# Finer-grained hand-offs in the last SwiGLU chunk, the down-projection start and the convolution tail, with a reordered Vector step and a split final store

A Trainium2 kernel in raw Bass, reviewed for correctness before it was run.

## The reference

~~~python
import numpy as np
import jax
import jax.numpy as jnp
def _softmax(x, axis=-1):
    return jax.nn.softmax(x, axis=axis)
def _gelu(x):
    return jax.nn.gelu(x, approximate=True)
def _silu(x):
    return jax.nn.silu(x)
def _sigmoid(x):
    return jax.nn.sigmoid(x)
def _layernorm(x, axis=-1, eps=1e-05):
    m = jnp.mean(x, axis=axis, keepdims=True)
    v = jnp.var(x, axis=axis, keepdims=True)
    return (x - m) / jnp.sqrt(v + eps)
def _scatter_add(tgt, idx, src, axis=0):
    return tgt.at[idx].add(src)
def _segment_sum(src, seg, n):
    return jax.ops.segment_sum(src, seg, n)
kernel_name = 'mk_cond_resid_d2_seqx_r8_608aa7'
def setup_inputs(seed: int=0):
    np.random.seed(seed)
    _w = jnp.asarray
    def _rec_inputs():
        import jax
        import jax.numpy as jnp
        _rk = jax.random.key(seed)
        x = 7.22e-05 + 1 * jax.random.normal(jax.random.fold_in(_rk, 1), (32, 32, 512), jnp.float32)
        _lenS = 32 - jax.random.randint(jax.random.fold_in(_rk, 7), (32,), 0, max(1, 32 // 4) + 1, jnp.int32)
        _lenS2 = 32 - jax.random.randint(jax.random.fold_in(_rk, 8), (32,), 0, max(1, 32 // 4) + 1, jnp.int32)
        itok_B_2_6 = jax.random.randint(jax.random.fold_in(_rk, 11), (32,), 2, 7, jnp.int32)
        itok_B_8_3872 = jax.random.randint(jax.random.fold_in(_rk, 12), (32,), 8, 3873, jnp.int32)
        return (x, itok_B_2_6, itok_B_8_3872)
    x, itok_B_2_6, itok_B_8_3872 = _rec_inputs()
    def _L0_cond_setup():
        import jax, jax.numpy as jnp
        import numpy as np
        B, N, H, F = (4, 64, 512, 1376)
        L, R, RANK = (1, 16, 16)
        SCALE = 0.5
        key = jax.random.key(seed)
        ks = jax.random.split(key, 12)
        nrm = lambda k, shape, fan: jax.random.normal(k, shape, jnp.float32) * fan ** (-0.5)
        inp = {'x': jax.random.normal(ks[0], (B, N, H), jnp.float32), 'W_gate': nrm(ks[1], (F, H), H), 'W_up': nrm(ks[2], (F, H), H), 'W_down': nrm(ks[3], (H, F), F), 'A_gate': nrm(ks[4], (L, R, RANK, H), H), 'B_gate': nrm(ks[5], (L, R, F, RANK), RANK), 'A_up': nrm(ks[6], (L, R, RANK, H), H), 'B_up': nrm(ks[7], (L, R, F, RANK), RANK), 'A_down': nrm(ks[8], (L, R, RANK, F), F), 'B_down': nrm(ks[9], (L, R, H, RANK), RANK), 'lora_indices': jax.random.randint(ks[10], (B,), 0, R), 'layer_idx': 0}
        return inp
    _L0_cond_all = _L0_cond_setup()
    _L0_cond_in = {k: v for k, v in _L0_cond_all.items() if k in ('W_gate', 'W_up', 'W_down', 'A_gate', 'B_gate', 'A_up', 'B_up', 'A_down', 'B_down')}
    del _L0_cond_all
    def _L1_cond_setup():
        import math
        import jax, jax.numpy as jnp
        import numpy as np
        H, N, B, L = (32, 64, 16, 512)
        DT_MIN, DT_MAX = (0.001, 0.1)
        def _get_kernel(log_dt, C, log_A_real, A_imag, length):
            Cc = C[..., 0] + 1j * C[..., 1]
            dt = jnp.exp(log_dt)
            A = -jnp.exp(log_A_real) + 1j * A_imag
            dtA = A * dt[:, None]
            P = dtA[:, :, None] * jnp.arange(length, dtype=jnp.float32)
            Cs = Cc * (jnp.exp(dtA) - 1.0) / A
            K = 2.0 * jnp.einsum('hn,hnl->hl', Cs, jnp.exp(P)).real
            return K
        key = jax.random.key(seed)
        ks = jax.random.split(key, 6)
        u = jax.random.normal(ks[0], (B, H, L), dtype=jnp.float32)
        length = jax.random.randint(ks[1], (B,), 0, L)
        log_dt = jax.random.uniform(ks[2], (H,), dtype=jnp.float32) * (math.log(DT_MAX) - math.log(DT_MIN)) + math.log(DT_MIN)
        C = jax.random.normal(ks[3], (H, N, 2), dtype=jnp.float32)
        log_A_real = jnp.log(0.5 * jnp.ones((H, N), dtype=jnp.float32))
        A_imag = math.pi * jnp.broadcast_to(jnp.arange(N, dtype=jnp.float32), (H, N))
        D = jax.random.normal(ks[4], (H,), dtype=jnp.float32)
        return {'u': u, 'length': length, 'log_dt': log_dt, 'C': C, 'log_A_real': log_A_real, 'A_imag': A_imag, 'D': D}
    _L1_cond_all = _L1_cond_setup()
    _L1_cond_in = {k: v for k, v in _L1_cond_all.items() if k in ('log_dt', 'C', 'log_A_real', 'A_imag', 'D')}
    del _L1_cond_all
    return {'x': x, 'itok_B_2_6': itok_B_2_6, 'itok_B_8_3872': itok_B_8_3872, 'L0_cond_W_gate': _L0_cond_in['W_gate'], 'L0_cond_W_up': _L0_cond_in['W_up'], 'L0_cond_W_down': _L0_cond_in['W_down'], 'L0_cond_A_gate': _L0_cond_in['A_gate'], 'L0_cond_B_gate': _L0_cond_in['B_gate'], 'L0_cond_A_up': _L0_cond_in['A_up'], 'L0_cond_B_up': _L0_cond_in['B_up'], 'L0_cond_A_down': _L0_cond_in['A_down'], 'L0_cond_B_down': _L0_cond_in['B_down'], 'L1_cond_log_dt': _L1_cond_in['log_dt'], 'L1_cond_C': _L1_cond_in['C'], 'L1_cond_log_A_real': _L1_cond_in['log_A_real'], 'L1_cond_A_imag': _L1_cond_in['A_imag'], 'L1_cond_D': _L1_cond_in['D']}
def reference(x, itok_B_2_6, itok_B_8_3872, L0_cond_W_gate, L0_cond_W_up, L0_cond_W_down, L0_cond_A_gate, L0_cond_B_gate, L0_cond_A_up, L0_cond_B_up, L0_cond_A_down, L0_cond_B_down, L1_cond_log_dt, L1_cond_C, L1_cond_log_A_real, L1_cond_A_imag, L1_cond_D):
    import jax
    import jax.numpy as jnp
    def _L0_cond_ref(x, W_gate, W_up, W_down, A_gate, B_gate, A_up, B_up, A_down, B_down, lora_indices, layer_idx):
        import jax, jax.numpy as jnp
        import numpy as np
        B, N, H, F = (4, 64, 512, 1376)
        L, R, RANK = (1, 16, 16)
        SCALE = 0.5
        def lora_add(base, inp, A, B):
            Ab = A[layer_idx][lora_indices]
            Bb = B[layer_idx][lora_indices]
            t = jnp.einsum('bri,bni->bnr', Ab, inp)
            return base + jnp.einsum('bor,bnr->bno', Bb, t) * SCALE
        gate = lora_add(jnp.einsum('bnh,fh->bnf', x, W_gate), x, A_gate, B_gate)
        up = lora_add(jnp.einsum('bnh,fh->bnf', x, W_up), x, A_up, B_up)
        act = jax.nn.silu(gate) * up
        down = lora_add(jnp.einsum('bnf,hf->bnh', act, W_down), act, A_down, B_down)
        return down
    def _L1_cond_ref(u, length, log_dt, C, log_A_real, A_imag, D):
        import math
        import jax, jax.numpy as jnp
        import numpy as np
        H, N, B, L = (32, 64, 16, 512)
        DT_MIN, DT_MAX = (0.001, 0.1)
        def _get_kernel(log_dt, C, log_A_real, A_imag, length):
            Cc = C[..., 0] + 1j * C[..., 1]
            dt = jnp.exp(log_dt)
            A = -jnp.exp(log_A_real) + 1j * A_imag
            dtA = A * dt[:, None]
            P = dtA[:, :, None] * jnp.arange(length, dtype=jnp.float32)
            Cs = Cc * (jnp.exp(dtA) - 1.0) / A
            K = 2.0 * jnp.einsum('hn,hnl->hl', Cs, jnp.exp(P)).real
            return K
        Bq, Hq, Lq = u.shape
        mask = (jnp.arange(Lq) < length[:, None]).astype(u.dtype)
        u_m = u * mask[:, None, :]
        kernel = _get_kernel(log_dt, C, log_A_real, A_imag, Lq)
        n = 2 * Lq
        k_f = jnp.fft.rfft(kernel, n=n)
        u_f = jnp.fft.rfft(u_m, n=n)
        y = jnp.fft.irfft(u_f * k_f, n=n)[..., :Lq]
        y = y + u_m * D[:, None]
        return y * mask[:, None, :]
    x = x + _L0_cond_ref(x, L0_cond_W_gate, L0_cond_W_up, L0_cond_W_down, L0_cond_A_gate, L0_cond_B_gate, L0_cond_A_up, L0_cond_B_up, L0_cond_A_down, L0_cond_B_down, itok_B_2_6, 0)
    x = x + _L1_cond_ref(x, itok_B_8_3872, L1_cond_log_dt, L1_cond_C, L1_cond_log_A_real, L1_cond_A_imag, L1_cond_D)
    return x
_drawn_inputs = setup_inputs
def setup_inputs(seed=0):
    import zlib
    import numpy as np
    out = dict(_drawn_inputs(seed))
    spreads = {'L1_cond_log_A_real': (-0.6931471824645996, 0.2)}
    factors = {}
    for name, (base, spread) in spreads.items():
        noise = np.random.default_rng([zlib.crc32(name.encode()), seed]).standard_normal(out[name].shape)
        drawn = base * np.exp(spread * noise) if base else spread * noise
        out[name] = jnp.asarray(drawn.astype(out[name].dtype))
    for name, factor in factors.items():
        out[name] = (out[name] * factor).astype(out[name].dtype)
    return out
~~~

## The kernel before

This version passed the check below.

Parts that the change does not touch are left out, as marked.

~~~python
import math
from contextlib import ExitStack
import numpy as np
import concourse.bass as bass
from concourse import mybir
from concourse.alu_op_type import AluOpType as ALU
F32 = mybir.dt.float32
F32R = mybir.dt.float32r
I32 = mybir.dt.int32
ACT = mybir.ActivationFunctionType
P = 128
NB, NN, H, F = 32, 32, 512, 1376
WARM = 3
WD_FIRST = 3
RANK, NAD = 16, 16
LORA_SCALE = 0.5
FC = -(-F // P)
KC = H // P
GB = P // RANK
NG = NB // GB
GT = GB * NN
TOK = NB * NN
HT = TOK // 2
NPART = (FC + 1) // 2
MODES = 64
PB = 2
LA, LJ = 16, 32
PAD = P
QN = 4
NQ = 4
SBUF0 = 16512
C_J, C_PHE, C_PHU, C_PHV, C_RANK, C_BLOCK, C_POS = 0, 32, 34, 36, 38, 39, 47
NCONST = C_POS + KC
LOG2E = 1.0 / math.log(2.0)
LN2_HI, LN2_LO = 0.693145751953125, 1.42860676533018518e-06
INV_2PI = 1.0 / (2.0 * math.pi)
PI2_1 = 6.28125
PI2_2 = 2.0 * math.pi - PI2_1
PI_IN = 3.1415925
ROUND = 1.5 * 2.0 ** 23
def constants():
    c = np.zeros((P, NCONST), np.float32)
    p = np.arange(P)
    imag = p // MODES
    c[:, C_J:C_J + LJ] = np.arange(LJ)
    for col, turns in ((C_PHE, (0.25, 0.0)), (C_PHU, (0.25, 0.5)), (C_PHV, (0.0, 0.25))):
        c[:, col] = np.array(turns)[imag]
        c[:, col + 1] = np.array(turns)[imag] * 2.0 * math.pi
    c[:, C_RANK] = p % RANK
    c[:, C_BLOCK:C_BLOCK + GB] = LORA_SCALE * (p[:, None] // RANK == np.arange(GB))
    c[:, C_POS:C_POS + KC] = (P - 1 - p[:, None]) + P * np.arange(KC)
    return c
def program(nc, x_t, x_rev, w_gu, w_d, a_gu, a_d, b_gu, b_d, idx_row, ints, params, skip, consts, out):
    ctx = ExitStack()
    with ctx:
        def sem(name):
            return ctx.enter_context(nc.semaphore(name))
        def at(name, kib, shape, dt=F32):
            return nc.alloc_sbuf_tensor_at(name, shape, dt, offset=SBUF0 + int(kib * 1024))
        ctx.enter_context(nc.sbuf_tensor("slab", [P, (207 * 1024) // 4], F32))
        b_raw = at("b_raw", 0, [P, NPART, NG, 2 * 2 * P])
        x_raw = at("x_raw", 16, [P, KC, TOK])
        agu_raw = at("agu_raw", 32, [P, NB, RANK, 2 * KC])
        ad_raw = at("ad_raw", 0, [P, NB, FC * RANK])
        ad_rows = [at(f"ad_rows{s}", 24 + 4 * s, [P, NB * RANK]) for s in range(2)]
        toep = [at(f"toep{q}", 8 * q, [P, QN, H]) for q in range(NQ)]
        b_hi = [at(f"b_hi{s}", 56 - 8 * s, [P, NG, 2 * P], F32R) for s in range(2)]
        b_lo = [at(f"b_lo{s}", 60 - 8 * s, [P, NG, 2 * P], F32R) for s in range(2)]
        w_hi = [at(f"w_hi{s}", 64 + 8 * s, [P, 2 * KC, P], F32R) for s in range(2)]
        w_lo = [at(f"w_lo{s}", 68 + 8 * s, [P, 2 * KC, P], F32R) for s in range(2)]
        w_raw = [at(f"w_raw{s}", 80 + 4 * s, [P, 2 * KC, P]) for s in range(2)]
        ha_hi = [at("ha_hi0", 72, [P, HT], F32R), at("ha_hi1", 56, [P, HT], F32R)]
        ha_lo = [at("ha_lo0", 76, [P, HT], F32R), at("ha_lo1", 60, [P, HT], F32R)]
        hs = [at(f"hs{s}", 80 + 4 * s, [P, 2, HT]) for s in range(2)]
        hb_hi = [at(f"hb_hi{s}", 64 + 4 * s, [P, HT], F32R) for s in range(2)]
        hb_lo = [at(f"hb_lo{s}", 66 + 4 * s, [P, HT], F32R) for s in range(2)]
        wd_raw = at("wd_raw", 32, [P, FC, H])
        trev = [at(f"trev{s}", 130 + 8 * s, [P, QN, H]) for s in range(2)]
        conv_tmp = [at(f"conv_tmp{s}", 80 + 2 * s, [P, QN, KC * NB]) for s in range(2)]
        t_mask = at("t_mask", 88, [P, 2, TOK])
        silu = [at(f"silu{s}", 88 + 4 * s, [P, TOK]) for s in range(2)]
        td_mask = at("td_mask", 88, [P, TOK])
        k_sb = at("k_sb", 92, [P, NN // 4, LA])
        ssm_e = at("ssm_e", 96, [P, NN, LJ])
        ssm_g = at("ssm_g", 100, [P, NN, LA])
        hid = at("hid", 102, [P, 2, FC * HT])
        ang = at("ang", 134, [P, NN * LJ])
        turn = at("turn", 138, [P, NN * LJ])
        amp = at("amp", 142, [P, NN * LJ])
        x1 = at("x1", 102, [P, NN, KC, NB])
        x_hi = at("x_hi", 146, [P, KC, TOK], F32R)
        x_lo = at("x_lo", 162, [P, KC, TOK], F32R)
        td_hi = at("td_hi", 146, [P, TOK], F32R)
        td_lo = at("td_lo", 150, [P, TOK], F32R)
# ... lines 95 to 118 left out
        banks = ctx.enter_context(nc.psum_tensor("banks", [P, 8, HT], F32))
        k_pad = nc.dram_tensor("k_pad", (NN, PAD + H), F32, kind="Internal").ap()
# ... lines 121 to 190 left out
        def by_k(w, k0, k1):
            return w[:].rearrange("p (g k) f -> p g k f", k=KC)[:, :, k0:k1, :]
        def spread(ap, dims):
            return bass.AP(tensor=ap.tensor, offset=ap.offset, ap=[list(ap.ap[0])] + dims)
        names = ("are dt x_ k_ r_ p_ s_ ai cr ci ar th r1 ra ea tnh sh sn em cm zre zim den rden "
# ... lines 196 to 206 left out
        def _(sp):
            def load_toeplitz(q, turn_):
                first = k_pad[0:1, 0:1]
                src = bass.AP(tensor=first.tensor, offset=(turn_ * NQ + q) * QN * (PAD + H) + PAD - (P - 1),
                              ap=[[1, P], [PAD + H, QN], [1, H]])
                sp.dma_start(toep[q][:], src).then_inc(d_t[q], 16)
            sp.dma_start(by_k(w_raw[0], 0, 1), by_k(w_gu[0], 0, 1)).then_inc(d_first, 16)
            sp.dma_start(x_raw[:, 0, 0:HT], x_t[:, 0, 0:HT]).then_inc(d_x_first, 16)
            sp.dma_start(x_raw[:, 0, HT:TOK], x_t[:, 0, HT:TOK]).then_inc(d_x[0], 16)
            sp.dma_start(idx_sb[:], idx_row).then_inc(d_idx, 16)
            sp.dma_start(by_k(w_raw[0], 1, KC), by_k(w_gu[0], 1, KC)).then_inc(d_w[0], 16)
# ... lines 218 to 220 left out
            def gather_a(batches):
# ... lines 222 to 224 left out
                for b, ad in zip(range(batches.start, batches.stop), ads):
                    sp.dma_start(agu_raw[:, b:b + 1, :, :].rearrange("p b r c -> p b (r c)"),
                                 a_gu[bass.ds(ad, 1), :, :].rearrange("o p c -> p o c")).then_inc(d_agu[b // GB], 16)
            gather_a(slice(0, GB))
            sp.dma_start(ints_sb[:], ints).then_inc(d_ints, 16)
# ... lines 230 to 235 left out
            def load_w(j, s):
                sp.wait_ge(wh_done, j - 1)
                sp.wait_ge(wl_done, j - 1)
                sp.dma_start(w_raw[s][:], w_gu[bass.ds(j, 1)].rearrange("o p c f -> p (o c) f")).then_inc(d_w[s], 16)
            with sp.Fori(0, 3) as i:
                load_w(2 * i + 2, 0)
# ... lines 242 to 245 left out
            with sp.Fori(0, NG) as g:
# ... lines 247 to 249 left out
                for i, ad in enumerate(ads):
                    sp.dma_start(ad_raw[:, bass.ds(g * GB + i, 1), :],
                                 a_d[bass.ds(ad, 1), :, :].rearrange("o p c -> p o c")).then_inc(d_ad, 16)
            load_w(9, 1)
            load_w(10, 0)
            sp.wait_ge(bh_done, FC)
            sp.wait_ge(bl_done, FC)
            sp.wait_ge(gu_done, FC - 1)
            sp.dma_start(wd_raw[:, 0:WD_FIRST, :], w_d[:, 0:WD_FIRST, :]).then_inc(d_wd[0], 16)
            sp.dma_start(wd_raw[:, WD_FIRST:FC, :], w_d[:, WD_FIRST:FC, :]).then_inc(d_wd[1], 16)
            sp.wait_ge(gu_done, FC)
            sp.dma_start(x_res[:], x_rev).then_inc(d_xres, 16)
            sp.wait_ge(zeros_ready, 1)
            sp.dma_start(k_pad[:, 0:PAD], zeros[:]).then_inc(d_kpad, 16)
            sp.wait_ge(k_ready, 1)
            for t in range(4):
                sp.dma_start(k_pad[t * 8:(t + 1) * 8, PAD:PAD + H].rearrange("h (j a) -> j h a", a=LA),
                             k_sb[t * LJ:(t + 1) * LJ]).then_inc(d_kpad, 16)
            sp.wait_ge(d_kpad, 16 * 5)
            sp.wait_ge(down_used, FC)
            for q in range(NQ):
                load_toeplitz(q, 0)
            for q in range(NQ):
                sp.wait_ge(rev_done, q + 1)
                load_toeplitz(q, 1)
            for t in range(2 * NQ):
                sp.wait_ge(out_ready, t + 1)
                sp.dma_start(out[:, t * QN:(t + 1) * QN, :],
                             x1[:, t * QN:(t + 1) * QN, :, :].rearrange("p n c b -> p n (c b)")).then_inc(d_out, 16)
            sp.wait_ge(d_out, 16 * 2 * NQ)
        @block.gpsimd
        def _(pool):
            chain = [0]
            def link(ins):
                chain[0] += 1
                ins.then_inc(pool_chain, 1)
                pool.wait_ge(pool_chain, chain[0])
            def gather_part(part):
                for g in range(NG):
                    nc.gpsimd.indirect_dma_start(
                        out=b_raw[:, part, g, :], out_offset=None, in_=b_gu,
                        in_offset=bass.IndirectOffsetOnAxis(ap=rows[:, part, g:g + 1], axis=0)).then_inc(d_b, 16)
            def split_w(j, s):
                pool.wait_ge(wh_done, j + 1)
                if not (isinstance(j, int) and j < 2):
# ... lines 295 to 297 left out
            pool.wait_ge(d_idx, 16)
            for batches in (slice(GB, 2 * GB), slice(NB - GB, NB - GB // 2)):
                _, ads = nc.values_load_multi_w_load_instructions(
                    idx_sb[0:1, batches], engines=[mybir.EngineType.Pool], min_val=0, max_val=NAD - 1,
                    skip_runtime_bounds_check_because="an adaptor's index")
                for b, ad in zip(range(batches.start, batches.stop), ads):
                    nc.gpsimd.dma_start(agu_raw[:, b:b + 1, :, :].rearrange("p b r c -> p b (r c)"),
                                        a_gu[bass.ds(ad, 1), :, :].rearrange("o p c -> p o c")
                                        ).then_inc(d_agu[1] if b < 2 * GB else d_agu_pool, 16)
            pool.wait_ge(idx_ready, 1)
            pool.wait_ge(d_agu[NG - 1], 8 * GB)
# ... lines 309 to 322 left out
            nc.gpsimd.tensor_tensor(
                amp[:].rearrange("p (h j) -> p h j", j=LJ), spread(small("ars"), [[1, NN], [0, LJ]]),
                spread(cst[:, C_J:C_J + LJ], [[0, NN], [1, LJ]]), ALU.mult).then_inc(s_ampin, 1)
            nc.gpsimd.tensor_tensor(
                amp_g[:].rearrange("p (h a) -> p h a", a=LA), spread(small("ar"), [[1, NN], [0, LA]]),
                spread(cst[:, C_J:C_J + LA], [[0, NN], [1, LA]]), ALU.mult).then_inc(s_ampin, 1)
            split_w(4, 0)
            pool.wait_ge(s_amp, 1)
# ... lines 331 to 359 left out
            split_wd(0, 0, 0)
            pool.wait_ge(gu_done, FC)
            for g in range(NG):
                nc.gpsimd.indirect_dma_start(
                    out=bd_raw[:, g, :], out_offset=None, in_=b_d,
                    in_offset=bass.IndirectOffsetOnAxis(ap=rows[:, NPART, g:g + 1], axis=0)).then_inc(d_bd, 16)
            for j in range(1, 5):
                split_wd(j, j, j % 2)
# ... lines 368 to 375 left out
        def _(act):
# ... lines 377 to 384 left out
            def split_b(pair, s):
                act.wait_ge(d_b, 64 * (pair + 1))
                if not (isinstance(pair, int) and pair == 0):
                    act.wait_ge(gu_done, 2 * pair + s - 1)
                nc.scalar.copy(b_hi[s][:], b_raw[:, bass.ds(pair, 1), :, s * 2 * P:(s + 1) * 2 * P].rearrange(
                    "p o g c -> p (o g) c")).then_inc(bh_done, 1)
            def make_silu(j, s):
                act.wait_ge(gu_done, j + 1)
                if not (isinstance(j, int) and j < 2):
                    act.wait_ge(hid_done, j - 1)
                nc.scalar.activation(silu[s][:], banks[:, 4 * s:4 * s + 2, :].rearrange("p h t -> p (h t)"),
                                     ACT.Silu).then_inc(silu_done, 1)
            def split_x(k):
                act.wait_ge(d_x[k], 16)
# ... lines 399 to 401 left out
            act.wait_ge(d_x_first, 16)
            nc.scalar.copy(x_hi[:, 0, 0:HT], x_raw[:, 0, 0:HT]).then_inc(first_hi, 1)
            act.wait_ge(d_x[0], 16)
            nc.scalar.copy(x_hi[:, 0, HT:TOK], x_raw[:, 0, HT:TOK]).then_inc(xh_done, 1)
            act.wait_ge(d_w[0], 16)
            nc.scalar.copy(by_k(w_hi[0], 1, KC), by_k(w_raw[0], 1, KC)).then_inc(wh_done, 1)
# ... lines 408 to 454 left out
            def split_wd(u, j, s):
# ... lines 456 to 459 left out
                else:
                    act.wait_ge(down_used, u - 1)
                nc.scalar.copy(wd_hi[s][:], wd_raw[:, bass.ds(j, 1), :].rearrange("p o c -> p (o c)")).then_inc(wdh_done, 1)
            def copy_ad(j, s):
                if isinstance(j, int) and j < 2:
                    act.wait_ge(d_ad, 16 * NB)
                    act.wait_ge(bl_done, 8)
                    act.wait_ge(bh_done, 8)
                else:
                    act.wait_ge(down_used, j - 1)
                nc.scalar.copy(ad_rows[s][:].rearrange("p (b r) -> p b r", r=RANK),
                               ad_raw[:, :, bass.ds(j * RANK, RANK)]).then_inc(ad_done, 1)
            def split_ha(j, s):
                if isinstance(j, int) and j == 0:
                    act.wait_ge(w_used, 10)
                elif isinstance(j, int) and j == 1:
                    act.wait_ge(gu_done, FC)
                else:
                    act.wait_ge(down_used, j - 1)
                act.wait_ge(hid_done, j + 1)
                nc.scalar.copy(ha_hi[s][:], hid[:, 0, bass.ds(j * HT, HT)]).then_inc(hh_done, 1)
            def split_a(j, s):
                copy_ad(j, s)
                split_ha(j, s)
                split_wd(j, j, s)
            split_a(0, 0)
            make_silu(10, 0)
            for j in range(1, 5):
                split_a(j, j % 2)
            act.wait_ge(d_bd, 16 * NG)
            for g in range(NG):
                nc.scalar.copy(bd_hi[:, g, :], bd_raw[:, g, :]).then_inc(bdh_done, 1)
                split_a(5 + g, (5 + g) % 2)
            split_a(9, 1)
            split_a(10, 0)
            def split_b_unit(j, s):
                if isinstance(j, int) and j < 2:
                    act.wait_ge(w_used, FC)
                else:
                    act.wait_ge(down_used, j + 10)
                nc.scalar.copy(hb_hi[s][:], hid[:, 1, bass.ds(j * HT, HT)]).then_inc(hh_done, 1)
            split_b_unit(0, 0)
            split_wd(FC, 0, 1)
            act.wait_ge(tdm_done, 1)
            nc.scalar.copy(td_hi[:], td_mask[:]).then_inc(tdh_done, 1)
            split_b_unit(1, 1)
            split_wd(FC + 1, 1, 0)
            with act.Fori(0, 4) as i:
                split_b_unit(2 * i + 2, 0)
                split_wd(2 * i + FC + 2, 2 * i + 2, 1)
                split_b_unit(2 * i + 3, 1)
                split_wd(2 * i + FC + 3, 2 * i + 3, 0)
            split_b_unit(10, 0)
            split_wd(2 * FC - 1, FC - 1, 1)
            act.wait_ge(hl_done, 2 * FC)
            for t in range(2 * NQ):
                act.wait_ge(d_t[t % NQ], 16 * (t // NQ + 1))
                if t >= 2:
                    act.wait_ge(conv_done, t - 1)
                nc.scalar.copy(trev[t % 2][:].rearrange("p n (d q) -> p (n d) q", q=P),
                               toep[t % NQ][:].rearrange("p n (d q) -> p (n d) q", q=P)[:, :, ::-1],
                               ).then_inc(rev_done, 1)
        @block.vector
        def _(dve):
            v = nc.vector
            chain = [0]
            def link(ins):
                chain[0] += 1
                ins.then_inc(dve_chain, 1)
                dve.wait_ge(dve_chain, chain[0])
            def split_x(k):
                dve.wait_ge(xh_done, k + 1)
                v.tensor_tensor(x_lo[:, k, :], x_raw[:, k, :], x_hi[:, k, :].bitcast(F32),
                                ALU.subtract).then_inc(xl_done, 1)
# ... lines 534 to 539 left out
            dve.wait_ge(first_hi, 2)
            low(x_lo[:, 0, 0:HT], x_raw[:, 0, 0:HT], x_hi[:, 0, 0:HT]).then_inc(first_lo, 1)
            dve.wait_ge(xh_done, 1)
            low(x_lo[:, 0, HT:TOK], x_raw[:, 0, HT:TOK], x_hi[:, 0, HT:TOK]).then_inc(xl_done, 1)
            dve.wait_ge(wh_done, 1)
            low(by_k(w_lo[0], 1, KC), by_k(w_raw[0], 1, KC), by_k(w_hi[0], 1, KC)).then_inc(wl_done, 1)
# ... lines 546 to 551 left out
            v.tensor_copy(rows[:, NPART, :], rows_f[:]).then_inc(idx_ready, 1)
            v.tensor_copy(block_sb[:], spread(cst[:, C_BLOCK:C_BLOCK + GB], [[PB, GB // PB], [0, NN], [1, PB]])).then_inc(
                block_ready, 1)
            dve.wait_ge(wh_done, 2)
            low(w_lo[1][:], w_raw[1][:], w_hi[1][:]).then_inc(wl_done, 1)
            dve.wait_ge(block_ready, 1)
            def keep_own(dst, src, groups):
                return v.tensor_tensor(
                    dst.rearrange("p (g q c) -> p g q c", g=groups, q=GB // PB),
                    spread(src, [[PB * NN, groups], [0, GB // PB], [1, PB * NN]]),
                    spread(block_sb[:], [[0, groups], [PB * NN, GB // PB], [1, PB * NN]]), ALU.mult)
            def mask_t(i):
                half, gu = i // 2, i % 2
                hb = slice(half * HT, (half + 1) * HT)
                dve.wait_ge(la_done, 2 * (half + 1))
                keep_own(t_mask[:, gu, hb], banks[:, 4 + half, gu * PB * NN * 2:(gu + 1) * PB * NN * 2],
                         2).then_inc(tm_done, 1)
# ... lines 569 to 575 left out
            def split_b(pair, s_):
                dve.wait_ge(bh_done, 2 * pair + s_ + 1)
                if not (isinstance(pair, int) and pair == 0):
                    dve.wait_ge(gu_done, 2 * pair + s_ - 1)
                v.tensor_tensor(b_lo[s_][:], b_raw[:, bass.ds(pair, 1), :, s_ * 2 * P:(s_ + 1) * 2 * P].rearrange(
                    "p o g c -> p (o g) c"), b_hi[s_][:].bitcast(F32), ALU.subtract).then_inc(bl_done, 1)
            split_b(0, 0)
            split_b(0, 1)
            def make_hid(j, s_):
                dve.wait_ge(silu_done, j + 1)
                v.tensor_tensor(hid[:, :, bass.ds(j * HT, HT)], silu[s_][:].rearrange("p (h t) -> p h t", h=2),
                                banks[:, 4 * s_ + 2:4 * s_ + 4, :], ALU.mult).then_inc(hid_done, 1)
            make_hid(0, 0)
            make_hid(1, 1)
# ... lines 590 to 605 left out
            link(v.scalar_tensor_tensor(small("dt", 2), pp, 1.0, ee, ALU.add, ALU.mult))
            def reduce_turns(r, x, k, turns=None):
                if turns is None:
                    link(v.tensor_scalar(k, x, INV_2PI, ROUND, ALU.mult, ALU.add))
# ... lines 610 to 629 left out
            phase(ang[:], C_PHE + 1)
            v.tensor_scalar(ang[:], ang[:], -PI_IN, None, ALU.max).then_inc(s_ang, 1)
            make_hid(2, 0)
            g_len = NN * LA
# ... lines 634 to 637 left out
            for part, col in ((0, C_PHU), (1, C_PHV)):
                seg = slice(part * g_len, (part + 1) * g_len)
                reduce_turns(ang_g[:, seg], ang_g[:, seg], turn_g[:, seg], c_col(col))
                phase(ang_g[:, seg], col + 1)
            v.tensor_scalar(ang_g[:], ang_g[:], -PI_IN, None, ALU.max).then_inc(s_ang, 1)
            dve.wait_ge(s_exp1, 4)
            link(v.scalar_tensor_tensor(s("em"), s("ea"), 1.0, s("tnh"), ALU.add, ALU.mult))
# ... lines 645 to 671 left out
            with dve.Fori(0, 2) as i:
                split_b(i + 3, 0)
                make_hid(2 * i + 5, 1)
                split_b(i + 3, 1)
                make_hid(2 * i + 6, 0)
            split_b(5, 0)
            make_hid(9, 1)
            def copy_h(j, s_):
                if isinstance(j, int) and j < 2:
                    dve.wait_ge(wl_done, FC)
                else:
                    dve.wait_ge(down_used, j - 1)
                v.tensor_copy(hs[s_][:], hid[:, :, bass.ds(j * HT, HT)]).then_inc(hs_done, 1)
            def split_ha(j, s_):
                dve.wait_ge(hh_done, j + 1)
                v.tensor_tensor(ha_lo[s_][:], hid[:, 0, bass.ds(j * HT, HT)], ha_hi[s_][:].bitcast(F32),
                                ALU.subtract).then_inc(hl_done, 1)
            def split_a(j, s_):
                copy_h(j, s_)
                split_ha(j, s_)
            split_a(0, 0)
            make_hid(10, 0)
            dve.wait_ge(k_mm, 1)
            v.tensor_tensor(k_sb[:], banks[:, 6, 0:NN // 4 * LA].rearrange("p (h a) -> p h a", a=LA), skip_sb[:],
                            ALU.add).then_inc(k_ready, 1)
            with dve.Fori(0, 5) as i:
                split_a(2 * i + 1, 1)
                split_a(2 * i + 2, 0)
            dve.wait_ge(wdl_done, FC)
            def split_hb(j, s_):
                dve.wait_ge(hh_done, FC + j + 1)
                v.tensor_tensor(hb_lo[s_][:], hid[:, 1, bass.ds(j * HT, HT)], hb_hi[s_][:].bitcast(F32),
                                ALU.subtract).then_inc(hl_done, 1)
                dve.wait_ge(wdh_done, FC + j + 1)
                v.tensor_tensor(wd_lo[1 - s_][:], wd_raw[:, bass.ds(j, 1), :].rearrange("p o c -> p (o c)"),
                                wd_hi[1 - s_][:].bitcast(F32), ALU.subtract).then_inc(wdl_done, 1)
            def residual(half, c, bank, n0=0, n1=NN):
                dve.wait_ge(y_done, half * KC + c + 1)
                ins = v.tensor_tensor(
                    x1[:, n0:n1, c, half * 2 * GB:(half + 1) * 2 * GB].rearrange("p n (q b) -> p q n b", b=PB),
                    banks[:, bank, :].rearrange("p (q n b) -> p q n b", n=NN, b=PB)[:, :, n0:n1, :],
                    x_res[:, c, half * HT:(half + 1) * HT].rearrange("p (q n b) -> p q n b", n=NN, b=PB)[
                        :, :, n0:n1, :], ALU.add)
                ins.then_inc(x1_done if half else bank_free, 1)
            split_hb(0, 0)
            dve.wait_ge(td_done, 1)
            keep_own(td_mask[:], banks[:, 4, 0:NG * PB * NN], NG).then_inc(tdm_done, 1)
            split_hb(1, 1)
            dve.wait_ge(tdh_done, 1)
            v.tensor_tensor(td_lo[:], td_mask[:], td_hi[:].bitcast(F32), ALU.subtract).then_inc(tdl_done, 1)
            dve.wait_ge(d_xres, 16)
            for c in range(KC):
                split_hb(2 + c, c % 2)
                residual(0, c, c)
            split_hb(6, 0)
            with dve.Fori(0, 2) as i:
                split_hb(2 * i + 7, 1)
                split_hb(2 * i + 8, 0)
            for c in range(KC - 1):
                residual(1, c, 4 + c)
            residual(1, KC - 1, 4 + KC - 1, 0, QN)
            residual(1, KC - 1, 4 + KC - 1, QN, NN)
            with dve.Fori(0, 2) as it:
                for q in range(NQ):
                    dve.wait_ge(conv_done, NQ * it + q + 1)
                    n0 = bass.ds(NQ * QN * it + QN * q, QN)
                    tmp = conv_tmp[q % 2]
                    v.tensor_tensor(tmp[:], banks[:, q, :].rearrange("p (n c) -> p n c", n=QN),
                                    spread(mask[:], [[0, QN], [1, KC * NB]]), ALU.mult).then_inc(bank_free, 1)
                    dve.wait_ge(bank_free, KC + NQ * it + q + 1)
                    x1n = x1[:, n0, :, :].rearrange("p n c b -> p n (c b)")
                    v.tensor_tensor(x1n, x1n, tmp[:], ALU.add).then_inc(out_ready, 1)
        @block.tensor
        def _(pe):
            mm = nc.tensor.matmul
            def three(dst, st_hi, st_lo, mv_hi, mv_lo, start, stop):
                mm(dst, st_hi, mv_hi, start=start, stop=False)
                mm(dst, st_hi, mv_lo, start=False, stop=False)
                return mm(dst, st_lo, mv_hi, start=False, stop=stop)
            def dense(s, half, gu):
                for k in range(KC):
                    c = gu * KC + k
                    hb = slice(half * HT, (half + 1) * HT)
                    last = three(banks[:, 4 * s + 2 * gu + half, :], w_hi[s][:, c, :], w_lo[s][:, c, :],
                                 x_hi[:, k, hb], x_lo[:, k, hb], k == 0, False)
                return last
            def lora(s):
                for half in range(2):
                    for gu in range(2):
                        for gg in range(2):
                            g = 2 * half + gg
                            last = three(banks[:, 4 * s + 2 * gu + half, gg * GT:(gg + 1) * GT],
                                         b_hi[s][:, g, gu * P:(gu + 1) * P], b_lo[s][:, g, gu * P:(gu + 1) * P],
                                         t_hi[:, gu, g * GT:(g + 1) * GT], t_lo[:, gu, g * GT:(g + 1) * GT],
                                         False, gg == 1)
                last.then_inc(gu_done, 1)
            pe.wait_ge(warm_ready, 1)
            for _ in range(WARM):
                last = mm(banks[:, 7, :], warm[:, 0:P], warm[:], start=True, stop=True)
            last.then_inc(warm_used, 1)
            pe.wait_ge(first_hi, 2)
            pe.wait_ge(first_lo, 2)
            for k in range(KC):
# ... lines 775 to 777 left out
                for half in range(2):
# ... lines 779 to 781 left out
                    for gu in range(2):
                        c = gu * KC + k
                        hb = slice(half * HT, (half + 1) * HT)
                        last = three(banks[:, 2 * gu + half, :], w_hi[0][:, c, :], w_lo[0][:, c, :],
                                     x_hi[:, k, hb], x_lo[:, k, hb], k == 0, False)
            last.then_inc(w_used, 1)
            for g in range(NG):
                if g < NG - 1:
# ... lines 790 to 793 left out
                for gu in range(2):
                    cols = slice((2 * gu + g % 2) * PB * NN, (2 * gu + g % 2 + 1) * PB * NN)
                    for k in range(KC):
                        c = gu * KC + k
                        for q in range(GB // PB):
                            b0 = g * GB + q * PB
                            last = mm(banks[q * PB * RANK:(q + 1) * PB * RANK, 4 + g // 2, cols],
                                      agu_raw[:, b0:b0 + PB, :, c].rearrange("p b r -> p (b r)"), x_raw[:, k, b0 * NN:(b0 + PB) * NN],
                                      start=(k == 0), stop=(k == KC - 1))
                last.then_inc(la_done, 1)
            pe.wait_ge(wh_done, 2)
            pe.wait_ge(wl_done, 2)
            for gu in (1, 0):
                for half in range(2):
                    if gu == 0:
                        pe.wait_ge(tm_done, 2 * half + 2)
                    last = dense(1, half, gu)
            last.then_inc(w_used, 1)
            pe.wait_ge(th_done, 4)
            pe.wait_ge(tl_done, 4)
# ... lines 814 to 817 left out
            def chunk(j, s):
                pe.wait_ge(wh_done, j + 1)
                pe.wait_ge(wl_done, j + 1)
                pe.wait_ge(hid_done, j - 1)
                for half in range(2):
                    for gu in range(2):
                        last = dense(s, half, gu)
                last.then_inc(w_used, 1)
                pe.wait_ge(bh_done, j + 1)
                pe.wait_ge(bl_done, j + 1)
# ... lines 828 to 832 left out
            pe.wait_ge(s_e, 2)
            pe.wait_ge(hid_done, 10)
            for h in range(NN // 4):
                for t in range(4):
                    last = mm(banks[t * LJ:(t + 1) * LJ, 6, h * LA:(h + 1) * LA], ssm_e[:, t * 8 + h, :],
                              ssm_g[:, t * 8 + h, :], start=True, stop=True)
            last.then_inc(k_mm, 1)
            def down(s, half_bank, order, mv_hi, mv_lo, s_w, start, waits=()):
                for n, c in enumerate(order):
                    if n < len(waits) and waits[n] is not None:
                        pe.wait_ge(*waits[n])
                    last = three(banks[:, half_bank + c, :], wd_hi[s_w][:, c * P:(c + 1) * P],
                                 wd_lo[s_w][:, c * P:(c + 1) * P], mv_hi, mv_lo, start, False)
                last.then_inc(down_used, 1)
            def unit_a(j, s, first=False, final=False):
                pe.wait_ge(ad_done, j + 1)
                pe.wait_ge(hs_done, j + 1)
                for g in range(NG):
                    for q in range(GB // PB):
                        b0 = g * GB + q * PB
                        last = mm(banks[q * PB * RANK:(q + 1) * PB * RANK, 4, g * PB * NN:(g + 1) * PB * NN],
                                  ad_rows[s][:, b0 * RANK:(b0 + PB) * RANK],
                                  hs[s][:, g // 2, (b0 * NN) % HT:(b0 * NN) % HT + PB * NN],
                                  start=first and g == 0, stop=final and g == NG - 1)
                if final:
                    last.then_inc(td_done, 1)
                pe.wait_ge(hh_done, j + 1)
                pe.wait_ge(hl_done, j + 1)
                pe.wait_ge(wdh_done, j + 1)
                pe.wait_ge(wdl_done, j + 1)
                if first:
                    pe.wait_ge(hid_done, FC)
                down(s, 0, range(KC), ha_hi[s][:], ha_lo[s][:], s, first)
            unit_a(0, 0, first=True)
            with pe.Fori(0, 4) as i:
                unit_a(2 * i + 1, 1)
                unit_a(2 * i + 2, 0)
            unit_a(9, 1)
            unit_a(10, 0, final=True)
            def unit_b(j, s, first=False):
                pe.wait_ge(hh_done, FC + j + 1)
                pe.wait_ge(hl_done, FC + j + 1)
                pe.wait_ge(wdh_done, FC + j + 1)
                pe.wait_ge(wdl_done, FC + j + 1)
                waits = ((k_ready, 1), None, (tdm_done, 1)) if first else ()
                down(s, 4, (2, 3, 0, 1), hb_hi[s][:], hb_lo[s][:], 1 - s, first, waits)
            def lora_down(half):
                for c in range(KC):
                    for gg in range(2):
                        g = 2 * half + gg
                        if half == 0 and c == 0:
                            pe.wait_ge(bdh_done, NG)
                            pe.wait_ge(bdl_done, NG)
                        last = three(banks[:, 4 * half + c, gg * GT:(gg + 1) * GT], bd_hi[:, g, c * P:(c + 1) * P],
                                     bd_lo[:, g, c * P:(c + 1) * P], td_hi[:, g * GT:(g + 1) * GT],
                                     td_lo[:, g * GT:(g + 1) * GT], False, gg == 1)
                    last.then_inc(y_done, 1)
            unit_b(0, 0, first=True)
            pe.wait_ge(tdh_done, 1)
            pe.wait_ge(tdl_done, 1)
            lora_down(0)
            with pe.Fori(0, 5) as i:
                unit_b(2 * i + 1, 1)
                unit_b(2 * i + 2, 0)
            lora_down(1)
            pe.wait_ge(x1_done, KC)
            with pe.Fori(0, 2) as it:
                for q in range(NQ):
                    pe.wait_ge(rev_done, NQ * it + q + 1)
                    pe.wait_ge(bank_free, NQ * it + q + 1)
                    if q == 1:
                        pe.wait_ge(x1_done, KC + 1)
                    for n in range(QN):
                        src = x1[:, bass.ds(NQ * QN * it + QN * q + n, 1), :, :].rearrange("p n c b -> p (n c b)")
                        for d in range(KC):
                            last = mm(banks[:, q, n * P + d * NB:(n + 1) * P], trev[q % 2][:, n, d * P:(d + 1) * P],
                                      src[:, 0:(KC - d) * NB], start=(d == 0), stop=(d == KC - 1))
                    last.then_inc(conv_done, 1)
def kernel(x, itok_B_2_6, itok_B_8_3872, L0_cond_W_gate, L0_cond_W_up, L0_cond_W_down, L0_cond_A_gate,
           L0_cond_B_gate, L0_cond_A_up, L0_cond_B_up, L0_cond_A_down, L0_cond_B_down, L1_cond_log_dt,
           L1_cond_C, L1_cond_log_A_real, L1_cond_A_imag, L1_cond_D):
    import concourse.bacc as bacc
    from concourse.bass_utils import run_bass_kernel_spmd
    def pad_f(a, axis, size=FC * P):
        width = [(0, 0)] * a.ndim
        width[axis] = (0, size - a.shape[axis])
        return np.pad(a, width)
    x = np.asarray(x)
    x_t = x.reshape(NB // PB, PB, NN, KC, P).transpose(4, 3, 0, 2, 1).reshape(P, KC, TOK)
    w = np.stack([pad_f(np.asarray(a), 0) for a in (L0_cond_W_gate, L0_cond_W_up)])
    w_gu = w.reshape(2, FC, P, KC, P).transpose(1, 4, 0, 3, 2).reshape(FC, P, 2 * KC, P)
    w_d = pad_f(np.asarray(L0_cond_W_down), 1).T.reshape(FC, P, KC, P)[..., ::-1].transpose(1, 0, 2, 3)
    w_d = w_d.reshape(P, FC, H)
# ... lines 926 to 934 left out
    ints = np.concatenate([np.tile(np.asarray(itok_B_8_3872), (P, 1)),
                           np.repeat(idx.reshape(NG, GB).T, RANK, axis=0)], axis=1)
    c = np.asarray(L1_cond_C)
    rates = np.stack([np.tile(np.asarray(L1_cond_log_dt), (MODES, 1)), np.asarray(L1_cond_log_A_real).T,
# ... lines 939 to 945 left out
    for name, v in (("x_t", x_t), ("x_rev", x_t[::-1]), ("w_gu", w_gu), ("w_d", w_d), ("a_gu", a_gu), ("a_d", a_d), ("b_gu", b_gu),
# ... lines 947 to 950 left out
        args.append(nc.dram_tensor(name, v.shape, mybir.dt.from_np(v.dtype), kind="ExternalInput").ap())
    out = nc.dram_tensor("out", (P, NN, KC * NB), F32, kind="ExternalOutput").ap()
# ... lines 953 to 957 left out
~~~

## The change

The change shortens the serial stretches of the kernel. The last gate/up chunk is activated and multiplied one token half at a time, so the down projection can claim banks 0 and 2 while banks 1 and 3 are still being read. The convolution is handed from the Tensor engine to the Vector engine in units of two channels instead of four, still rotating over four banks, and the last store is cut in two. The low part of the adaptor's down term is computed before the next half-B split, because `lora_down(0)` needs it sooner.

~~~diff
--- before.py
+++ after.py
@@ -27,8 +27,9 @@
 LA, LJ = 16, 32
 PAD = P
 QN = 4
 NQ = 4
+HN = QN // 2
 SBUF0 = 16512
 C_J, C_PHE, C_PHU, C_PHV, C_RANK, C_BLOCK, C_POS = 0, 32, 34, 36, 38, 39, 47
 NCONST = C_POS + KC
 LOG2E = 1.0 / math.log(2.0)
@@ -75,9 +76,9 @@
         hb_hi = [at(f"hb_hi{s}", 64 + 4 * s, [P, HT], F32R) for s in range(2)]
         hb_lo = [at(f"hb_lo{s}", 66 + 4 * s, [P, HT], F32R) for s in range(2)]
         wd_raw = at("wd_raw", 32, [P, FC, H])
         trev = [at(f"trev{s}", 130 + 8 * s, [P, QN, H]) for s in range(2)]
-        conv_tmp = [at(f"conv_tmp{s}", 80 + 2 * s, [P, QN, KC * NB]) for s in range(2)]
+        conv_tmp = [at(f"conv_tmp{s}", 80 + 2 * s, [P, HN, KC * NB]) for s in range(2)]
         t_mask = at("t_mask", 88, [P, 2, TOK])
         silu = [at(f"silu{s}", 88 + 4 * s, [P, TOK]) for s in range(2)]
         td_mask = at("td_mask", 88, [P, TOK])
         k_sb = at("k_sb", 92, [P, NN // 4, LA])
@@ -271,13 +272,14 @@
                 load_toeplitz(q, 0)
             for q in range(NQ):
                 sp.wait_ge(rev_done, q + 1)
                 load_toeplitz(q, 1)
-            for t in range(2 * NQ):
-                sp.wait_ge(out_ready, t + 1)
-                sp.dma_start(out[:, t * QN:(t + 1) * QN, :],
-                             x1[:, t * QN:(t + 1) * QN, :, :].rearrange("p n c b -> p n (c b)")).then_inc(d_out, 16)
-            sp.wait_ge(d_out, 16 * 2 * NQ)
+            cuts = list(range(0, NN, QN)) + [NN - HN, NN]
+            for n0, n1 in zip(cuts, cuts[1:]):
+                sp.wait_ge(out_ready, n1 // HN)
+                sp.dma_start(out[:, n0:n1, :],
+                             x1[:, n0:n1, :, :].rearrange("p n c b -> p n (c b)")).then_inc(d_out, 16)
+            sp.wait_ge(d_out, 16 * (len(cuts) - 1))
         @block.gpsimd
         def _(pool):
             chain = [0]
             def link(ins):
@@ -482,9 +484,13 @@
                 copy_ad(j, s)
                 split_ha(j, s)
                 split_wd(j, j, s)
             split_a(0, 0)
-            make_silu(10, 0)
+            act.wait_ge(gu_done, FC)
+            act.wait_ge(hid_done, FC - 2)
+            for half in range(2):
+                nc.scalar.activation(silu[0][:, half * HT:(half + 1) * HT], banks[:, half, :],
+                                     ACT.Silu).then_inc(silu_done, 1)
             for j in range(1, 5):
                 split_a(j, j % 2)
             act.wait_ge(d_bd, 16 * NG)
             for g in range(NG):
@@ -514,9 +520,9 @@
             act.wait_ge(hl_done, 2 * FC)
             for t in range(2 * NQ):
                 act.wait_ge(d_t[t % NQ], 16 * (t // NQ + 1))
                 if t >= 2:
-                    act.wait_ge(conv_done, t - 1)
+                    act.wait_ge(conv_done, 2 * (t - 1))
                 nc.scalar.copy(trev[t % 2][:].rearrange("p n (d q) -> p (n d) q", q=P),
                                toep[t % NQ][:].rearrange("p n (d q) -> p (n d) q", q=P)[:, :, ::-1],
                                ).then_inc(rev_done, 1)
         @block.vector
@@ -689,9 +695,12 @@
             def split_a(j, s_):
                 copy_h(j, s_)
                 split_ha(j, s_)
             split_a(0, 0)
-            make_hid(10, 0)
+            for half in range(2):
+                dve.wait_ge(silu_done, FC + half)
+                v.tensor_tensor(hid[:, half, (FC - 1) * HT:FC * HT], silu[0][:, half * HT:(half + 1) * HT],
+                                banks[:, 2 + half, :], ALU.mult).then_inc(hid_done, 1)
             dve.wait_ge(k_mm, 1)
             v.tensor_tensor(k_sb[:], banks[:, 6, 0:NN // 4 * LA].rearrange("p (h a) -> p h a", a=LA), skip_sb[:],
                             ALU.add).then_inc(k_ready, 1)
             with dve.Fori(0, 5) as i:
@@ -715,11 +724,11 @@
                 ins.then_inc(x1_done if half else bank_free, 1)
             split_hb(0, 0)
             dve.wait_ge(td_done, 1)
             keep_own(td_mask[:], banks[:, 4, 0:NG * PB * NN], NG).then_inc(tdm_done, 1)
-            split_hb(1, 1)
             dve.wait_ge(tdh_done, 1)
             v.tensor_tensor(td_lo[:], td_mask[:], td_hi[:].bitcast(F32), ALU.subtract).then_inc(tdl_done, 1)
+            split_hb(1, 1)
             dve.wait_ge(d_xres, 16)
             for c in range(KC):
                 split_hb(2 + c, c % 2)
                 residual(0, c, c)
@@ -731,15 +740,15 @@
                 residual(1, c, 4 + c)
             residual(1, KC - 1, 4 + KC - 1, 0, QN)
             residual(1, KC - 1, 4 + KC - 1, QN, NN)
             with dve.Fori(0, 2) as it:
-                for q in range(NQ):
-                    dve.wait_ge(conv_done, NQ * it + q + 1)
-                    n0 = bass.ds(NQ * QN * it + QN * q, QN)
-                    tmp = conv_tmp[q % 2]
-                    v.tensor_tensor(tmp[:], banks[:, q, :].rearrange("p (n c) -> p n c", n=QN),
-                                    spread(mask[:], [[0, QN], [1, KC * NB]]), ALU.mult).then_inc(bank_free, 1)
-                    dve.wait_ge(bank_free, KC + NQ * it + q + 1)
+                for u in range(2 * NQ):
+                    dve.wait_ge(conv_done, 2 * NQ * it + u + 1)
+                    n0 = bass.ds(2 * NQ * HN * it + HN * u, HN)
+                    tmp = conv_tmp[u % 2]
+                    v.tensor_tensor(tmp[:], banks[:, u % NQ, 0:HN * P].rearrange("p (n c) -> p n c", n=HN),
+                                    spread(mask[:], [[0, HN], [1, KC * NB]]), ALU.mult).then_inc(bank_free, 1)
+                    dve.wait_ge(bank_free, KC + 2 * NQ * it + u + 1)
                     x1n = x1[:, n0, :, :].rearrange("p n c b -> p n (c b)")
                     v.tensor_tensor(x1n, x1n, tmp[:], ALU.add).then_inc(out_ready, 1)
         @block.tensor
         def _(pe):
@@ -859,11 +868,10 @@
                 pe.wait_ge(hh_done, j + 1)
                 pe.wait_ge(hl_done, j + 1)
                 pe.wait_ge(wdh_done, j + 1)
                 pe.wait_ge(wdl_done, j + 1)
-                if first:
-                    pe.wait_ge(hid_done, FC)
-                down(s, 0, range(KC), ha_hi[s][:], ha_lo[s][:], s, first)
+                waits = ((hid_done, FC), None, (hid_done, FC + 1)) if first else ()
+                down(s, 0, (0, 2, 1, 3), ha_hi[s][:], ha_lo[s][:], s, first, waits)
             unit_a(0, 0, first=True)
             with pe.Fori(0, 4) as i:
                 unit_a(2 * i + 1, 1)
                 unit_a(2 * i + 2, 0)
@@ -898,17 +906,21 @@
             pe.wait_ge(x1_done, KC)
             with pe.Fori(0, 2) as it:
                 for q in range(NQ):
                     pe.wait_ge(rev_done, NQ * it + q + 1)
-                    pe.wait_ge(bank_free, NQ * it + q + 1)
                     if q == 1:
                         pe.wait_ge(x1_done, KC + 1)
-                    for n in range(QN):
-                        src = x1[:, bass.ds(NQ * QN * it + QN * q + n, 1), :, :].rearrange("p n c b -> p (n c b)")
-                        for d in range(KC):
-                            last = mm(banks[:, q, n * P + d * NB:(n + 1) * P], trev[q % 2][:, n, d * P:(d + 1) * P],
-                                      src[:, 0:(KC - d) * NB], start=(d == 0), stop=(d == KC - 1))
-                    last.then_inc(conv_done, 1)
+                    for h in range(2):
+                        u = 2 * q + h
+                        pe.wait_ge(bank_free, 2 * NQ * it + u + 1)
+                        for n in range(HN):
+                            src = x1[:, bass.ds(NQ * QN * it + HN * u + n, 1), :, :].rearrange(
+                                "p n c b -> p (n c b)")
+                            for d in range(KC):
+                                last = mm(banks[:, u % NQ, n * P + d * NB:(n + 1) * P],
+                                          trev[q % 2][:, HN * h + n, d * P:(d + 1) * P],
+                                          src[:, 0:(KC - d) * NB], start=(d == 0), stop=(d == KC - 1))
+                        last.then_inc(conv_done, 1)
 def kernel(x, itok_B_2_6, itok_B_8_3872, L0_cond_W_gate, L0_cond_W_up, L0_cond_W_down, L0_cond_A_gate,
            L0_cond_B_gate, L0_cond_A_up, L0_cond_B_up, L0_cond_A_down, L0_cond_B_down, L1_cond_log_dt,
            L1_cond_C, L1_cond_log_A_real, L1_cond_A_imag, L1_cond_D):
     import concourse.bacc as bacc
~~~

## The check

The check is the build for the chip, then a run in the instruction-level simulator with its race detector on. The run must end, and the outputs must be finite and agree with the reference within bounds. The ways it can end:

A. it passes
B. a data race: two accesses to the same memory (SBUF, PSUM or DRAM) that nothing orders, a PSUM bank conflict among them
C. a semaphore race: a wait that different increments can meet, or an increment or clear that is not ordered with a wait and can change what the wait sees
D. deadlock or hang: instructions wait on each other for ever, whether the build finds the cycle, the simulator stops, or the run times out
E. NaN or inf turns up in an output or on the way
F. wrong values: finite, but they differ from the reference by more than the check allows
G. a read of memory that was never written or still holds another tile's data, or an access out of bounds
H. the build refuses the kernel: no space, an operand or instruction that the hardware rules do not allow, or a check of the builder such as low-precision accumulation
I. the chip stops the program with an error

## The review, before the run

**Last chunk, banks 0 to 3.** Chunk 10 uses s=0, so gate halves are in banks 0 and 1 and up halves in banks 2 and 3.
- ACT keeps the old guards: `gu_done` 11, and `hid_done` 9, which frees `silu[0]` from chunk 8. It now raises `silu_done` to 11 and then 12.
- DVE waits `silu_done, FC + half`, that is 11 and 12. It multiplies by `banks[:, 2 + half, :]` and raises `hid_done` to 11 and 12.
- PE visits `(0, 2, 1, 3)` with waits at positions 0 and 2. At `hid_done` 11, bank 0 has been read by ACT (through `silu_done` 11) and bank 2 by DVE. At 12 the same holds for banks 1 and 3.
- No two engines meet in a bank. While PE fills 0 and 2, ACT can only be in 1 and DVE in 3.

**The new meaning of `hid_done` 11.** It now covers only half 0 of chunk 10, so every reader of that chunk matters.
- `split_ha(10)` waits 11 and reads `hid[:, 0, ...]`, which is half 0.
- `copy_h(10)` reads both halves, but waits `down_used` 9. The first `down_used` follows PE's wait for `hid_done` 12.
- `split_b_unit(10)` reads half 1 after `down_used` 20, by the same chain.
- `chunk` and the k matmuls wait for at most 10.
- A wait for `hid_done` 11 in an omitted line would be weakened. None is visible, so this place deserves the least trust.

**Moved `split_hb(1, 1)`.** DVE now waits `tdh_done` first. ACT produces it after `tdm_done` and before `split_b_unit(1, 1)`, so it needs nothing from the moved step. PE's `unit_b(0)` needs only `split_hb(0)`, `k_ready` and `tdm_done`. `lora_down(0)` comes before `unit_b(1)`. There is no cycle. ACT rewrites `hb_hi[1]` and `wd_hi[0]` only after `down_used` 13, which needs the moved step's `hl_done` and `wdl_done`.

**Convolution counts.** Let v = 8·it + u, from 0 to 15.
- Bank v%4: PE waits `bank_free` v+1. For v<4 that is `residual(0, v, v)`. For v≥4 the multiply of unit v-4 gives 4+(v-4)+1 = v+1. Exact.
- DVE waits `conv_done` v+1, then its own `bank_free` 4+v+1 before reading `tmp`. Exact.
- `trev[t%2]`: the previous user t-2 ends with unit 2t-3, which makes `conv_done` 2t-2. ACT waits `2 * (t - 1)`. Exact.
- Channels: PE uses 16·it+2u+n and DVE uses `bass.ds(16·it+2u, 2)`. The in-place add touches only channels whose matmuls are complete.
- q=0 covers channels 0 to 3, ready at `x1_done` 4. The rest wait for 5 at q=1, before u=2.
- Stationary index `HN * h + n` runs 0 to 3 within each `trev`.

**PSUM flags.** Each group starts with d=0 over its full 128 columns, and the n=1 group starts after n=0 has finished. As the Trainium skill's "PSUM — Partial Sum Buffer" page says, a starting matmul clears the bank's written bits but not its data, so n=0's sums stay. DVE reads `0:HN * P` = 256 columns, all written.

**Stores.** `cuts` gives 0, 4, ..., 28, 30, 32, which is nine stores. The waits are 2, 4, ..., 14, 15, 16 against 16 `out_ready` increments. The final wait is 16·9. Each store reads channels disjoint from later adds.

**Buffers and shapes.** `conv_tmp` shrinks to 1 KiB inside the old footprint and keeps its two-deep rotation. The split ACT and DVE operands are all [128, 512]. `td_mask` reuses `silu[0]` only after `td_done`, on the engine that read it.

**Deadlock.** For its bank, unit 4 needs only unit 0's multiply. `trev` turn 2 needs `conv_done` 2. The second `toep` loads need `rev_done` up to 4, which needs `conv_done` 4. All of these progress.

**Numerics and build.** Products and each bank's accumulation order are unchanged. The DVE loop has about twice as many register expressions, which is a small build risk.

Chances: A 92%, B 2.5%, C 0.5%, D 1.5%, E 0.3%, F 1.2%, G 0.5%, H 1.3%, I 0.2%.

Forecast: A

## The result

The version passed the check.

## Which parts matter

Each of these was run through the same check:

- the change without its part at lines 79 to 279 (from `conv_tmp = [at(f"conv_tmp{s}", 80 + 2 * s, [P, QN, KC * NB]) for s in `) of the kernel before: was refused by the build ("AssertionError: tensor_tensor free size mismatch: AP[0] has 512 elements per partition, AP[1] has 256 elements per partition /   line 964, in kernel: program(nc, *args, out) /   line 527, in program: @block.vector")
- the change without its part at lines 719 to 741 (from `split_hb(1, 1)`) of the kernel before: was refused by the build ("AssertionError: tensor_tensor free size mismatch: AP[0] has 256 elements per partition, AP[1] has 512 elements per partition /   line 965, in kernel: program(nc, *args, out) /   line 528, in program: @block.vector")
- the change without its part at lines 863 to 910 (from `if first:`) of the kernel before: failed with a data race ("PsumBankConflict: PSUM bank conflict (core 0): PE WRITE(banks) and the earlier Activation READ(banks) both use PSUM bank 1, partitions 0-31, and nothing orders them: the earlier instruction is Activation instruction #56 and engine PE is only synchronized with Activation instructions through #55. Two engines may not access one 2048-byte PSUM bank within the same 32-partition quadrant at the same time, reads included and whether or not their bytes overlap (here partitions 0-127 on Activation and 0-127 on PE): the bank is one single-ported RAM per partition")

## Why

The riskiest place is the start of the down projection over the banks of the last gate/up chunk. That chunk uses s=0, so its gate halves are in banks 0 and 1 and its up halves in banks 2 and 3. After the change, ACT reads bank 0 and then bank 1 in two activations. DVE multiplies by `banks[:, 2 + half, :]` and raises `hid_done` to 11 and then 12.

PE orders itself with `waits = ((hid_done, FC), None, (hid_done, FC + 1)) if first else ()` and visits the banks as `(0, 2, 1, 3)`. At `hid_done` 11, DVE has waited for `silu_done` 11, so bank 0 is free of ACT and bank 2 is free of DVE. At 12 the same holds for banks 1 and 3.

A run shows that this part is needed. With the Tensor engine's part taken back, PE waited only for `hid_done` 11 and then visited banks 0, 1, 2, 3. The simulator reported `PE WRITE(banks) and the earlier Activation READ(banks) both use PSUM bank 1`, with nothing ordering them. This is what the counts predict: 11 now means half 0 only, and bank 1 belongs to half 1.

The same narrowing of `hid_done` 11 is harmless for the other visible readers of chunk 10. `split_ha(10)` reads half 0, which 11 still covers. `copy_h(10)` and `split_b_unit(10)` wait for `down_used` 9 and 20. DVE's own `split_ha(10)` and `split_hb(10)` wait through `hh_done` for the ACT copies of the same halves. PE signals no `down_used` before it has passed its wait for 12.

In the convolution the counts waited for on `conv_done`, `bank_free` and `out_ready` were rescaled together. For unit v, PE waits for `bank_free` v+1. For v from 0 to 3 that is `residual(0, v, v)`, and afterwards it is the multiply of unit v-4, which used the same bank. DVE waits for `conv_done` v+1, and for its own `bank_free` v+5 before it adds `tmp`.

ACT's `2 * (t - 1)` waits for both units of the previous user of `trev[t % 2]`. Left at `t - 1`, the wait at t=2 would be met after one unit, and the copy could overwrite channels 2 and 3 of `trev[0]` while PE still needed them (not run).

The nine stores wait for `n1 // HN`, that is 2, 4, up to 14, then 15 and 16. There are exactly 16 `out_ready` increments. Each wait therefore covers every channel of its store. Waiting for `t + 1` as before would have let stores run ahead of the adds (not run).

Moving `split_hb(1, 1)` is safe because ACT makes `td_hi` before `split_b_unit(1, 1)`, and `lora_down(0)` stands before `unit_b(1)` on PE. Nothing that DVE now waits for depends on the moved step.

The other two partial runs settle less. Both were refused over a free size mismatch, 512 against 256 elements and the reverse. `conv_tmp` and the DVE loop had been put out of step in each. They show that the tile shape and the loop belong together. They say nothing about the stores or the moved step, which were taken back in the same runs and never simulated. The bank conflict run also ended before its convolution loop could be judged. What each of these pieces would do alone is not run.

## On a chip

The pass gives no timing, so whether the finer hand-offs save time on a chip is open; nothing shown measures it. The Trainium skill's "PSUM — Partial Sum Buffer" page says that hardware neither stalls nor arbitrates a bank collision, so on a chip too the split start of the down projection rests on the two `hid_done` waits in the code and the `silu_done` waits behind them.

## The review in hindsight

The forecast of A was right. The deciding step was mapping chunk 10 to banks 0 to 3 and asking what each value of `hid_done` now proves: "At `hid_done` 11, bank 0 has been read by ACT (through `silu_done` 11) and bank 2 by DVE. At 12 the same holds for banks 1 and 3." The run without the Tensor engine's part failed in bank 1 against an Activation read, which this accounting predicts.

The review also looked past the changed lines, to other visible readers of chunk 10's `hid`, and closed each one it named by a wait; it did not name DVE's `split_hb(10)`, which `hh_done` orders. It named omitted waits for `hid_done` 11 as the place of least trust. The pass showed no fault there, and the printed text allowed no more.

The convolution counts were worked out with one running index over both trips of the loop, and the `trev` wait was checked against the last unit of the previous user. Both hold as written.

## What to carry to other kernels

When one signal is split into two, the old threshold keeps its number but covers less. List every waiter on that semaphore and ask which bytes and which PSUM banks the old value still proves free; here a consumer that kept the old threshold and bank order was reported as unordered with an Activation read in bank 1. When the unit of a hand-off is halved, change the tile shapes and loops together and recheck every wait count on both sides; two partial versions were refused over a size mismatch between `conv_tmp` and the DVE loop, but a stale count is not a size mismatch.
